# A change to a kernel

A Trainium2 kernel in raw Bass. Each change is traced through the code before it is run; then its result is given, and at the end why.

## The inputs

From the reference program:

~~~python
kernel_name = 'mk_adaln_ffn_d1_seqx_r8_fa4d2c'
_drawn_inputs = setup_inputs
def setup_inputs(seed: int=0):
    np.random.seed(seed)
    _w = jnp.asarray
    def _rec_inputs():
        import jax
        import jax.numpy as jnp
        _rk = jax.random.key(seed)
        x = -0.000125 + 0.9999 * jax.random.normal(jax.random.fold_in(_rk, 1), (128, 32, 512), jnp.float32)
        _lenS = 32 - jax.random.randint(jax.random.fold_in(_rk, 7), (128,), 0, max(1, 32 // 4) + 1, jnp.int32)
        _lenS2 = 32 - jax.random.randint(jax.random.fold_in(_rk, 8), (128,), 0, max(1, 32 // 4) + 1, jnp.int32)
        cond_128 = 0.0061147 + 1.02565 * jax.random.normal(jax.random.fold_in(_rk, 11), (128, 128), jnp.float32)
        fside_S_0 = -0.022604 + 0.987366 * jax.random.normal(jax.random.fold_in(_rk, 12), (32,), jnp.float32)
        return (x, cond_128, fside_S_0)
    x, cond_128, fside_S_0 = _rec_inputs()
    def _L0_cond_setup():
        import jax, jax.numpy as jnp
        import numpy as np
        from jax import lax
        N, C_IN, L = (32, 32, 512)
        C_OUT, K, GROUPS = (32, 9, 4)
        C_DIM, PAD, STRIDE = (128, 4, 1)
        key = jax.random.key(seed)
        k1, k2, k3, k4, k5 = jax.random.split(key, 5)
        x = jax.random.normal(k1, (N, C_IN, L), dtype=jnp.float32)
        c = jax.random.normal(k2, (N, C_DIM), dtype=jnp.float32)
        weight = jax.random.normal(k3, (C_OUT, C_IN // GROUPS, K), dtype=jnp.float32)
        c_weight = jax.random.normal(k4, (C_OUT, C_DIM), dtype=jnp.float32)
        bias = jax.random.normal(k5, (C_OUT,), dtype=jnp.float32)
        return {'x': x, 'c': c, 'weight': weight, 'c_weight': c_weight, 'bias': bias}
    _L0_cond_all = _L0_cond_setup()
    _L0_cond_in = {k: v for k, v in _L0_cond_all.items() if k in ('weight', 'c_weight')}
    del _L0_cond_all
    def _L0_ffn_setup():
        import jax, jax.numpy as jnp
        import numpy as np
        D = 512
        F = 1376
        B, S = (4, 256)
        key = jax.random.key(seed)
        k_x, k_g, k_u, k_d = jax.random.split(key, 4)
        scale = 0.02
        return {'x': jax.random.normal(k_x, (B, S, D), dtype=jnp.float32), 'W_gate': jax.random.normal(k_g, (F, D), dtype=jnp.float32) * scale, 'W_up': jax.random.normal(k_u, (F, D), dtype=jnp.float32) * scale, 'W_down': jax.random.normal(k_d, (D, F), dtype=jnp.float32) * scale}
    _L0_ffn_all = _L0_ffn_setup()
    _L0_ffn_in = {k: v for k, v in _L0_ffn_all.items() if k in ('W_gate', 'W_up', 'W_down')}
    del _L0_ffn_all
    return {'x': x, 'cond_128': cond_128, 'fside_S_0': fside_S_0, 'L0_cond_weight': _L0_cond_in['weight'], 'L0_cond_c_weight': _L0_cond_in['c_weight'], 'L0_ffn_W_gate': _L0_ffn_in['W_gate'], 'L0_ffn_W_up': _L0_ffn_in['W_up'], 'L0_ffn_W_down': _L0_ffn_in['W_down']}
def setup_inputs(seed=0):
    import zlib
    import numpy as np
    out = dict(_drawn_inputs(seed))
    spreads = {}
    factors = {}
    for name, (base, spread) in spreads.items():
        noise = np.random.default_rng([zlib.crc32(name.encode()), seed]).standard_normal(out[name].shape)
        drawn = base * np.exp(spread * noise) if base else spread * noise
        out[name] = jnp.asarray(drawn.astype(out[name].dtype))
    for name, factor in factors.items():
        out[name] = (out[name] * factor).astype(out[name].dtype)
    return out
~~~

## The kernel

This version passes the check below. Parts that the changes do not touch are left out, as marked.

~~~python
from contextlib import ExitStack
import concourse.bass as bass
from concourse import mybir
F32 = mybir.dt.float32
F32R = mybir.dt.float32r
BF16 = mybir.dt.bfloat16
ALU = mybir.AluOpType
ACT = mybir.ActivationFunctionType
P = 128
def adaln_ffn(nc, x, cond, bias, conv_w, ctx_w, w_gate, w_up, w_down, out):
    N, CH, L = x.shape
    _, CG, TAPS = conv_w.shape
    F = w_gate.shape[0]
    G = CH // CG
    PAD = TAPS // 2
    R = P // CG
    KC = L // P
    JJ = P // R
    WB = 4
    STEPS = L // R // WB
    TOK = WB * P
    OB = TOK // N
    FC = -(-F // P)
    HEAD_P = R - PAD
    HEAD0 = HEAD_P * CG
    HALO = TAPS - 1
    QN = HALO + R
    TB0 = (R - HALO) * CG
    ROW = L + PAD
    CPG = STEPS + 1
# ... lines 31 to 35 left out
    KINDS = 7
    RAW_A1, RAW_A2, K_S2, K_S1, K_S3, RAW_B2, K_S4 = range(KINDS)
# ... lines 38 to 49 left out
    NG = 3
    NNAT = 4
# ... lines 52 to 60 left out
    def down_at(g, f, half, part):
        return base(g) + PRODUCTS + 2 * f + part + (2 * FC if g == 0 and half == 1 else 0)
    TOTAL = base(G)
# ... lines 64 to 74 left out
    with ExitStack() as ctx:
        def sb(name, shape, dt=F32, stack=ctx):
            return stack.enter_context(nc.sbuf_tensor(name, shape, dt))
        def sem(name):
# ... lines 79 to 84 stand in the diff
        with ExitStack() as early:
            x_gate = sb("x_gate", [P, KC, P], F32, early)
            t_all = sb("t_all", [P, 4, 2, P], F32, early)
            up1 = sb("up1", [P, TOK], F32R, early)
            reorder = sb("reorder", [P, P], F32, early)
        g_hi = sb("g_hi", [P, NG, TOK], F32R)
        g_lo = sb("g_lo", [P, NG, TOK], F32R)
        stage = sb("stage", [P, KC, CG, P])
        mix = sb("mix", [P, 5, TOK])
        w_nat = sb("w_nat", [P, NNAT, ROW])
        xt_hi = sb("xt_hi", [P, (2 * WB + 1) * P], F32R)
        xt_lo = sb("xt_lo", [P, (2 * WB + 1) * P], F32R)
        x_in = sb("x_in", [P, CG, HALO + P + HALO])
        x_turn = sb("x_turn", [P, 2 * WB * P])
        win = sb("win", [P, JJ, P])
# ... lines 100 to 110 stand in the diff
        def paired(grp):
            return grp >= PAIRED
        def down_nat(f):
            return w_nat[:, (f + 2) % NDOWN, 0:L].rearrange("d (q f) -> d q f", q=KC)
        x_first = g_all[:, 0:KC - 1, :, :].rearrange("p i a t -> p i (a t)").rearrange("p i (c l) -> p i c l", c=CG)
        win_first = g_all[:, 3:3 + KC, :, :].rearrange("p i a t -> p i (a t)").rearrange("p i (w n) -> p i w n", w=JJ)
        s_first = {K_S1: g_all[:, 7, :, :], K_S2: g_all[:, 8, :, :], K_S3: g_all[:, 10, :, :], K_S4: g_all[:, 9, :, :]}
        blk_first = copy0.rearrange("n (b r c) -> n b r c", b=WB, r=R)
        res = g_all[:, 8:10, :, :].rearrange("p a b t -> p (a b) t")
        ctx_w_rep = res[:, 0, :].rearrange("d (g p o) -> d g p o", g=G, p=R)
        cond_nat = res[:, 1, 0:P]
        cond_t = res[:, 1, P:2 * P]
        ctx_w_nat = res[0:CH, 1, 256:384]
        conv_w_t = res[0:CG * TAPS, 1, 384:384 + 3 * CH // 2].bitcast(BF16).rearrange("k (a o) -> k a o", a=3)
        conv_w_nat = res[0:CH, 1, 432:432 + CG * TAPS]
        conv_w_rest = res[0:CG * TAPS, 2, 160:160 + 2 * CH].rearrange("k (a o) -> k a o", a=2)
        one = res[0:1, 2, 256:257]
        bias_col = res[:, 2, 448:448 + G]
# ... lines 129 to 133 left out
        banks = [ctx.enter_context(nc.psum_tensor(f"bank{n}", [P, TOK], F32)) for n in range(8)]
        chain_ps = (banks[0], banks[1])
        second_ps, third_ps = banks[2], banks[3]
        xt_ps, conv_ps, gate_ps, up_ps = banks[4:8]
        setup_a, setup_b = banks[1], banks[2]
# ... lines 139 to 144 left out
        consts = sem("consts")
        setup_t = sem("setup_t")
        ctx_w_ready = sem("ctx_w_ready")
        cond_ready = sem("cond_ready")
# ... lines 149 to 153 left out
        toep_done = sem("toep_done")
# ... lines 155 to 170 left out
        x_loaded = sem("x_loaded")
        x_blocked = sem("x_blocked")
        x_turned = sem("x_turned")
# ... lines 174 to 180 stand in the diff
        conv_out = sem("conv_out")
        staged = [sem(f"staged{i}") for i in range(KC)]
        s_done = {k: sem(f"s_done{k}") for k in (K_S1, K_S2, K_S3, K_S4)}
# ... lines 184 to 223 left out
        def slot_w(s, part, q, w):
            at = (2 * part + q) * P
            return ring[:, s % NS, at:at + w]
        def up1_w(part, q, w):
            at = (2 * part + q) * P
            return up1[:, at:at + w]
        def up1_half(part, w):
            return up1[:, 2 * part * P:2 * (part + 1) * P].rearrange("p (q f) -> p q f", q=2)[:, :, 0:w]
        def slot_half(s, part, w):
            return ring[:, s % NS, 2 * part * P:2 * (part + 1) * P].rearrange("p (q f) -> p q f", q=2)[:, :, 0:w]
# ... lines 234 to 241 left out
        def x_place(grp, i):
            return x_first[:, i - 1] if grp == 0 and i > 0 else x_in[:, :, HALO:HALO + P]
        def blocks(grp, k):
            return blk_first if grp == 0 and k % 2 == 1 else x_blk
        def copy_block(copy, grp, k):
            r0 = (k % 2) * WB * R
            copy(blocks(grp, k)[:, :, :, :], x_place(grp, k // 2)[:, :, r0:r0 + WB * R]
# ... lines 249 to 265 stand in the diff
            return ((w_hi, v_hi), (w_lo, v_hi), (w_hi, v_lo))
        def ahead(g, m):
            steps = (("split", RAW_A1), ("split", RAW_A2), ("split", RAW_B2), ("sum", K_S1), ("split", K_S1), ("sum", K_S3),
                     ("split", K_S3), ("sum", K_S2), ("split", K_S2), ("sum", K_S4), ("split", K_S4))
            n = m - (FC if g == 0 else 3)
            return steps[n] if g + 1 < G and 0 <= n < len(steps) else (None, None)
        def stage_window(queue, grp, i, w):
            queue.dma_start(stage[w * R:(w + 1) * R, i, :, :].rearrange("r o n -> r (o n)"), windows(grp, i)[:, w, :]
# ... lines 274 to 276 left out
        def _(sp):
            def load_x(grp, i):
                if grp > 0:
                    size = P + HALO if paired(grp) and i < KC - 1 else P
                    for quad in range(NB):
                        for c in range(CQ):
                            sp.dma_start(x_in[quad * QUAD:(quad + 1) * QUAD, c::CQ, HALO:HALO + size],
# ... lines 284 to 327 left out
            def stage_step(grp, k):
                sp.wait_ge(conv_out, CPG * grp + k + 2)
# ... lines 330 to 350 left out
            sp.wait_ge(conv_out, CPG - 1)
            for w in range(WB - 2):
                stage_window(sp, 0, KC - 1, w)
            sp.wait_ge(conv_out, CPG)
# ... lines 355 to 358 left out
            for g in range(G):
                if g > 0:
                    refill(product_at(g, 0, 0))
                for f in range(FC):
# ... lines 363 to 369 left out
                    if g + 1 < G and k in (1, 3, 5):
                        sp.wait_ge(x_turned, STEPS * (g + 1) + k + 1)
# ... lines 372 to 389 left out
                for m, (f, half) in enumerate(units(g)):
                    if g + 2 < G and m == (FC if g == 0 else 0):
                        sp.wait_ge(x_turned, STEPS * (g + 2))
# ... lines 393 to 399 left out
                    if g == 0 or half == 1:
                        for part in range(2):
                            refill(down_at(g, f, half, part))
# ... lines 403 to 407 left out
            for tt in range(2 * OB):
                sp.wait_ge(y_stored[tt], LD * G)
        @block.gpsimd
# ... lines 411 to 420 stand in the diff
            pool.affine_select(out=sel, in_=sel, compare_op=ALU.not_equal, fill=1.0, base=0,
                               pattern=[[-1, TAPS], [-TAPS, CG]], channel_multiplier=1).then_inc(consts, 1)
            def block_x(grp, k):
                pool.wait_ge(x_first_loaded[k // 2], LD)
                if k > 1:
                    pool.wait_ge(x_turned, k - 1)
# ... lines 427 to 441 left out
            def mix_t_lo(f):
                w = width(f)
                if f == 1:
                    pool.wait_ge(hc_done[K_S1], hc_count(0, 1))
# ... lines 446 to 450 left out
            def pad_x(grp):
                pool.wait_ge(x_turned, STEPS * grp + STEPS - 2)
                pool.memset(x_in[:, :, HALO + P:], 0.0).then_inc(x_padded, 1)
# ... lines 454 to 457 left out
            pool.tensor_copy(bias_rep.rearrange("a g (r o) -> a g r o", r=R),
                             bias_row.rearrange("a (g r o) -> a g r o", g=G, r=1).broadcast_to([1, G, R, CG])).then_inc(consts, 1)
            block_x(0, 1)
            block_x(0, 2)
            wrap(0)
            block_x(0, 3)
            block_x(0, 4)
# ... lines 465 to 471 stand in the diff
            mix_t(0)
            mix_t_lo(0)
            mix_h_first(0)
            mix_h_first(1)
            for g in range(G):
                for f in range(FC):
# ... lines 478 to 482 left out
                    if g + 1 < G and paired(g + 1) and f == STEPS - 1:
                        pad_x(g + 1)
        @block.tensor
        def _(pe):
            def keep_busy(*columns):
# ... lines 488 to 501 stand in the diff
            def ctx_products(groups):
# ... lines 503 to 509 stand in the diff
            def toep_products():
                pe.wait_ge(conv_w_ready, 1)
                for q in range(QN):
                    bank, at = (setup_a, setup_b)[q // (QN // 2)], (q % (QN // 2)) * CH
                    first = QN - 1 - q
                    for n in range(3):
                        mm = pe.matmul(bank[:, at:at + CH], select[:, first:first + R, :], conv_w_t[:, n, :],
                                       start=n == 0, stop=n == 2)
                mm.then_inc(toep_mm, 1)
            def turn_x(grp, k):
                if k == 0:
                    pe.wait_ge(x_blocked_first, 1)
                    pe.wait_ge(conv_w_ready, 1)
# ... lines 523 to 580 stand in the diff
            def turn_up(f):
                w = width(f)
                pe.wait_ge(nat_wrapped, 2 * f + 2)
# ... lines 584 to 587 left out
                for i in range(KC):
                    mm = pe.transpose(up_ps[:, i * P:i * P + w], w_nat[0:w, (2 * f + 1) % NNAT, PAD + i * P:PAD + (i + 1) * P], ident[0:w, 0:w])
                mm.then_inc(up_turned, 1)
            def down_bank(f):
                return gate_ps if f == 0 else (second_ps, chain_ps[1])[f % 2]
            def turn_down(f):
# ... lines 594 to 603 left out
                for q in range(KC):
                    mm = pe.transpose(down_bank(f)[0:w, q * P:(q + 1) * P], down_nat(f)[:, q, 0:w], ident[:])
                mm.then_inc(down_turned, 1)
            def product(g, f, kind):
                n, w, s = FC * g + f, width(f), product_at(g, f, kind)
                bank = (chain_ps[f % 2], second_ps, chain_ps[f % 2], third_ps, chain_ps[f % 2], chain_ps[f % 2], third_ps)[kind]
# ... lines 610 to 643 left out
                for q in range(2):
                    if f == (1 if g == 0 else 0):
                        pe.wait_ge(hc_done[kind], hc_count(g, q, kind))
                    for t, (wt, hv) in enumerate(terms(slot_w(s, 0, q, w), slot_w(s, 1, q, w), hc_hi[:, kind, q, :], hc_lo[:, kind, q, :])):
                        mm = pe.matmul(bank[0:w, :], wt, hv, start=fresh and q == 0 and t == 0, stop=q == 1 and t == 2,
                                       skip_group_check=not fresh)
                mm.then_inc(product_done[kind], 1)
            def plain(operand, weights, bank, half, q, done):
# ... lines 652 to 655 left out
                else:
                    w_hi, w_lo = (slot_w(product_at(0, 0, weights), part, q, w) for part in range(2))
                for t, (wt, hv) in enumerate(terms(w_hi, w_lo, hc_hi[:, operand, q, :], hc_lo[:, operand, q, :])):
                    mm = pe.matmul(bank[0:w, :], wt, hv, start=half == 0 and q == 0 and t == 0, stop=half == 1 and q == 1 and t == 2,
                                   skip_group_check=True)
                if q == 1 and done is not None:
# ... lines 662 to 668 stand in the diff
                    pe.wait_ge(conv_out, CPG - 1)
                    pe.wait_ge(w_made[K_S4], 1)
                plain(RAW_A1, None, third_ps, 0, q, product_done[5])
                plain(RAW_B1, RAW_A1, chain_ps[0], 0, q, product_done[0])
                if q == 0:
                    pe.wait_ge(conv_out, CPG)
                plain(RAW_B1, None, conv_ps, 0, q, product_done[4])
            def second_half(q):
# ... lines 677 to 679 left out
                plain(RAW_A2, K_S4, third_ps, 1, q, product_done[3])
                plain(RAW_B2, RAW_A2, chain_ps[0], 1, q, product_done[1])
                plain(RAW_B2, K_S4, conv_ps, 1, q, product_done[6])
            def down(g, m):
# ... lines 684 to 688 left out
                else:
                    for part in range(2):
                        s = down_at(g, f, half, part)
                        pe.wait_ge(slot_loaded[s % NS], LD * loads_in_slot(s))
                if f == 0 and half == 0:
                    if g > 0:
                        pe.wait_ge(y_added, 2 * OB * g)
                    else:
# ... lines 697 to 703 stand in the diff
                    if g == 0:
                        pe.wait_ge(down_made, FC)
                wd_hi, wd_lo = (ring[0:w, down_at(g, f, half, part) % NS, :] for part in range(2))
                for tt in range(OB):
                    at = slice(tt * P, (tt + 1) * P)
                    hi, lo = g_hi[0:w, u % NG, at], g_lo[0:w, u % NG, at]
                    for t, (gs, wd) in enumerate(((hi, wd_hi), (hi, wd_lo), (lo, wd_hi))):
                        mm = pe.matmul(acc(half, tt)[:], gs, wd, start=f == 0 and t == 0, stop=f == FC - 1 and t == 2)
                    if f == FC - 1 and tt < OB - 1:
                        mm.then_inc(y_done, 1)
                mm.then_inc(down_done, 1)
            turn_conv_w()
            keep_busy(P, P, P)
            toep_products()
# ... lines 718 to 731 stand in the diff
                    turn_gate(0)
                if k == 2:
                    turn_up(0)
# ... lines 735 to 742 left out
            for g in range(G):
                conv = g + 1 < G
# ... lines 745 to 781 left out
        def _(act):
            def hi(dst, src):
                return act.activation(dst, src, ACT.Copy)
            def split_toep(grp):
                if grp == 0:
                    act.wait_ge(toep_done, 2)
                else:
                    act.wait_ge(conv_done, CPG * grp)
                if grp == 1:
                    act.wait_ge(toep_mm, 2)
                    hi(toep[:, 1:G, HALO:2 * HALO, :], xt_ps[:, 0:(G - 1) * HALF].rearrange("p (g q o) -> p g q o", g=G - 1, o=CG)).then_inc(toep_done, 1)
                    act.wait_ge(toep_done, 3)
                if paired(grp):
                    for at in (0, P):
# ... lines 796 to 803 stand in the diff
                last = hi(xt_hi[:, 0:2 * WB * P], x_turn[:])
# ... lines 805 to 819 stand in the diff
                    act.wait_ge(used, count)
                    act.wait_ge(slot_stored[s % NS], LD * made_in_slot(s - NS))
            def w_raw(f, kind, src):
                s = product_at(0, f, kind)
                take_slot(s)
                hi(slot_half(s, 0, width(f)), src).then_inc(w_hi_done, 1)
            def w_mixed(f, kind):
# ... lines 827 to 829 left out
                hi(slot_half(s, 0, width(f)), t_all[:, T_OF[kind], :, 0:width(f)]).then_inc(w_hi_done, 1)
            def prepare(f, part):
                w = width(f)
                if part == 0:
# ... lines 834 to 837 left out
                    hi(x_gate[:, :, 0:w], gate_ps[:].rearrange("p (i f) -> p i f", i=KC)[:, :, 0:w]).then_inc(gate_kept, 1)
# ... lines 839 to 852 left out
            def split_down(f):
# ... lines 854 to 857 left out
                bank = gate_ps if f == 0 else (second_ps, chain_ps[1])[f % 2]
                hi(ring[0:w, down_at(0, f, 0, 0) % NS, :], bank[0:w, :]).then_inc(down_hi_done, 1)
            def split_h(g, kind, q):
# ... lines 861 to 867 left out
                elif kind >= K_S1:
                    act.wait_ge(conv_done, CPG)
                elif kind == K_S2:
                    act.wait_ge(product_done[4], 1)
                hi(dst, src).then_inc(hc_hi_done[kind], 1)
            def split_b1(q):
                act.wait_ge(staged[q], STAGED)
                hi(hc_part(hc_hi, RAW_B1, q), staged_at(1, 0, q)).then_inc(hc_hi_done[RAW_B1], 1)
# ... lines 876 to 881 left out
            def copy_chain(n, f, kind):
                done, to, copied = {0: (product_done[0], copy0, copied0), 2: (product_done[2], copy2, copied2),
# ... lines 884 to 893 left out
                hi(to[0:w], chain_ps[f % 2][0:w, :]).then_inc(copied, 1)
# ... lines 895 to 903 left out
            def split_g(g, m):
# ... lines 905 to 914 left out
                hi(g_hi[0:w, u % NG, :], g_all[0:w, f, half, :]).then_inc(g_hi_done, 1)
            def keep_ctx(n, groups):
                act.wait_ge(ctx_mm, n + 1)
                for g in groups:
                    last = act.activation(ctxb[:, g, :], ctx_bank(g)[:, g * P:(g + 1) * P], ACT.Identity, bias=bias_col[:, g:g + 1])
                last.then_inc(ctx_done, 1)
# ... lines 921 to 942 stand in the diff
                    split_h(0, RAW_A1, k - 6)
                    split_b1(k - 6)
                if k == 6:
                    keep_ctx(2, range(1, G))
            act.wait_ge(conv_out, CPG - 1)
            for w in range(WB - 2, WB):
                stage_window(act, 0, KC - 1, w)
            act.wait_ge(conv_out, CPG)
            for w in range(JJ - 2, JJ):
# ... lines 952 to 961 left out
            for kind in (K_S1, K_S2):
# ... lines 963 to 967 left out
            for g in range(G):
                conv = g + 1 < G
                if g > 0:
                    copy_chain(FC * g, 0, 0)
                for f in range(1 if g == 0 else 0, FC):
                    n, k = FC * g + f, f - lag(g)
                    more = g == 0 and f + 1 < FC
                    last = f == FC - 1
                    if more:
                        prepare(f + 1, 0)
# ... lines 978 to 985 stand in the diff
                            split_down(0)
                    copy_chain(n, f, 2)
                    silu_a(n, f)
                    if conv and 0 <= k < STEPS and not more:
                        split_pairs(g + 1, k)
                    if last:
# ... lines 992 to 995 left out
                    if g == 0 and k == 0:
                        split_toep(1)
# ... lines 998 to 1000 left out
                    if conv and 0 <= k < STEPS and more:
# ... lines 1002 to 1018 left out
        def _(dve):
            def lo(dst, src, hi_part):
                return dve.tensor_tensor(dst, src, hi_part.bitcast(F32), ALU.subtract)
            def copy_ctx_w():
                dve.wait_ge(ctx_mm, 1)
                dve.tensor_copy(ctx_w_rep, up_ps[:, 0:CH].rearrange("d (g a o) -> d g a o", g=G, a=1)
                                .broadcast_to([P, G, R, CG])).then_inc(ctx_w_ready, 1)
            def split_conv_w():
                dve.wait_ge(setup_t, 1)
                for n in range(3):
                    rest = xt_ps[0:CG * TAPS, 0:CH] if n == 0 else conv_w_rest[:, n - 1, :]
                    last = dve.tensor_copy(conv_w_t[:, n, :], rest)
                    if n < 2:
                        last.then_inc(setup_t, 1)
# ... lines 1033 to 1035 left out
                last.then_inc(conv_w_ready, 1)
            def read_toep():
                dve.wait_ge(toep_mm, 1)
                q0 = QN // 2
# ... lines 1040 to 1071 stand in the diff
                for half in range(2 if paired(grp) else 1):
                    at = l0 + half * HALO
                    last = dve.transpose(x_turn[:, half * WB * P:(half + 1) * WB * P],
# ... lines 1075 to 1092 stand in the diff
                lo(slot_half(s, 1, w), src, slot_half(s, 0, w)).then_inc(w_made[kind], 1)
            def prepare(f, part):
                w = width(f)
                up = up_ps[:].rearrange("p (i f) -> p i f", i=KC)
                if part == 0:
                    w_lo(f, RAW_A1, x_gate[:, 0:2, 0:w])
                    w_lo(f, RAW_A2, x_gate[:, 2:4, 0:w])
                elif part == 1:
                    if f == 0:
                        dve.wait_ge(w_hi_done, w_hi_count(f, K_S4))
                        lo(up1_half(1, w), up[:, 0:2, 0:w], up1_half(0, w))
                    w_lo(f, K_S4, up[:, 2:4, 0:w])
                    if f > 0:
                        dve.wait_ge(w_made[K_S1], f)
# ... lines 1107 to 1112 left out
                elif f in BY_VECTOR:
                    w_lo(f, K_S1, t_all[:, T1, :, 0:w])
                    w_lo(f, K_S2, t_all[:, T2, :, 0:w])
            def split_down(f):
                w = width(f)
                dve.wait_ge(down_hi_done, f + 1)
                bank = gate_ps if f == 0 else (second_ps, chain_ps[1])[f % 2]
# ... lines 1120 to 1133 stand in the diff
                if k % 2 == 0 and grp > 0:
                    dve.wait_ge(staged[(i - 1) % KC], STAGED * (grp if i == 0 else grp + 1))
# ... lines 1136 to 1145 stand in the diff
                last.then_inc(conv_out, 1)
            def read_pairs(grp, k):
                i = k // 2
                if k % 2 == 0:
                    dve.wait_ge(staged[(i - 1) % KC], STAGED * (grp if i == 0 else grp + 1))
                dve.wait_ge(conv_done, CPG * grp + k + 2)
                lower, upper = slice(0, HALF), slice(HALF, P)
                halves = ((conv_ps, lower, upper), (xt_ps, upper, lower))
                w0 = k % 2 * WB
                to = [windows(grp, i)[mine, w0:w0 + WB, :] for _, mine, _ in halves]
                for n, (bank, mine, other) in enumerate(halves):
                    dve.tensor_tensor(to[n], bank[other, :].rearrange("p (w n) -> p w n", w=WB),
                                      ctxb[other, grp:grp + 1, :].broadcast_to([HALF, WB, P]), ALU.add).then_inc(conv_lo_out, 1)
                for n, (bank, mine, other) in enumerate(halves):
                    dve.wait_ge(conv_lo_out, (2 * STEPS + 2) * (grp - PAIRED) + 2 * k + n + 2)
                    last = dve.tensor_tensor(to[n], bank[mine, :].rearrange("p (w n) -> p w n", w=WB), to[n], ALU.add)
                if k == STEPS - 1:
                    last.then_inc(conv_lo_out, 1)
                    dve.wait_ge(conv_lo_out, (2 * STEPS + 2) * (grp - PAIRED + 1))
                    last = dve.tensor_copy(windows(grp, i)[HEAD0:P, JJ - 1, :], head[HEAD0:P, :])
                last.then_inc(conv_out, 1)
            def mix_h_first(kind, q):
                a1, a2, b1, b2 = (staged_at(half, side, q) for half in range(2) for side in range(2))
                s = {k: by_channel(s_first[k][:, q, :]) for k in s_first}
                if kind == K_S1:
                    dve.wait_ge(staged[q], STAGED)
                    dve.wait_ge(staged[2 + q], STAGED)
                    dve.tensor_tensor(s[K_S1], b1, b2, ALU.add).then_inc(s_done[K_S1], 1)
                elif kind == K_S2:
                    dve.wait_ge(ctx_mm, 3)
                    dve.wait_ge(s_done[K_S1], q + 1)
                    dve.tensor_tensor(s[K_S2], s[K_S1], a1, ALU.subtract).then_inc(s_done[K_S2], 1)
# ... lines 1178 to 1181 left out
            def mix_h(g, kind, q):
                a1, a2, b1, b2 = (staged_at(half, side, q) for half in range(2) for side in range(2))
                if kind == K_S1:
                    dve.wait_ge(staged[q], STAGED * (g + 1))
                    dve.wait_ge(hc_done[RAW_B2], hc_count(g, q))
                    dve.tensor_tensor(b2, b1, b2, ALU.add).then_inc(s_done[K_S1], 1)
                elif kind == K_S3:
                    dve.wait_ge(staged[q], STAGED * (g + 1))
                    dve.wait_ge(s_done[K_S1], hc_count(g, q))
# ... lines 1191 to 1199 left out
            def split_h(g, kind, q):
                dve.wait_ge(hc_hi_done[kind], hc_count(g, q, kind))
                lo(hc_part(hc_lo, kind, q), hc_source(g, kind, q), hc_part(hc_hi, kind, q)).then_inc(hc_done[kind], 1)
            def split_b1(q):
                dve.wait_ge(hc_hi_done[RAW_B1], q + 1)
                lo(hc_part(hc_lo, RAW_B1, q), staged_at(1, 0, q), hc_part(hc_hi, RAW_B1, q)).then_inc(hc_done[RAW_B1], 1)
# ... lines 1206 to 1217 left out
            def up_b(n, f):
                dve.wait_ge(copied4, n)
                w = width(f)
                dve.tensor_tensor(copy4[0:w], third_ps[0:w, :], copy4[0:w], ALU.add).then_inc(up_b_done, 1)
            def up_a(n, f):
                dve.wait_ge(product_done[6], n + 1)
                w = width(f)
                dve.tensor_tensor(copy2[0:w], third_ps[0:w, :], copy2[0:w], ALU.add).then_inc(up_a_done, 1)
# ... lines 1226 to 1237 left out
            def split_g(g, m):
# ... lines 1239 to 1241 left out
                lo(g_lo[0:w, u % NG, :], g_all[0:w, f, half, :], g_hi[0:w, u % NG, :]).then_inc(g_lo_done, 1)
            def add_residual(g, half):
                for tt in range(OB):
                    at = half * OB + tt
                    dve.wait_ge(res_loaded[at], LD * (g + 1))
                    if tt < OB - 1:
                        dve.wait_ge(y_done, 2 * (OB - 1) * g + (OB - 1) * half + tt + 1)
                    else:
                        dve.wait_ge(down_done, UNITS * g + units(g).index((FC - 1, half)) + 1)
# ... lines 1251 to 1264 stand in the diff
                    split_b1(0)
                read_conv(0, k)
                if 1 <= k <= 3:
# ... lines 1268 to 1279 left out
            for kind in (K_S1, K_S2):
# ... lines 1281 to 1287 left out
            for g in range(G):
                conv = g + 1 < G
                for f in range(1 if g == 0 else 0, FC):
                    n, k = FC * g + f, f - lag(g)
                    more = g == 0 and f + 1 < FC
                    last = f == FC - 1
# ... lines 1294 to 1364 left out
~~~

## The check

Each version is built for the chip and then run in the instruction-level simulator with its race detector on. The run must end, and the outputs must be finite and agree with the reference within bounds. A version can fail by a data race, a semaphore race, a deadlock, NaN or inf, wrong values, a read of memory that it has not written, or a refusal by the build. The simulator fills memory that was never written with NaN and refuses most reads of bytes that still belong to an earlier tile.

## Change 1, to the kernel above

~~~diff
--- before.py
+++ after.py
@@ -79,6 +79,9 @@
             return ctx.enter_context(nc.semaphore(name))
         saved = nc.dram_tensor("saved", [SAVED, P, TOK], F32, kind="Internal").ap()
         g_all = sb("g_all", [P, FC, 2, TOK])
+        with ExitStack() as early:
+            sb("hc_ahead", [P, K_S1, 2, TOK], F32, early)
+            xt_first = sb("xt_first", [P, STEPS * WB * P], F32, early)
         hc_hi = sb("hc_hi", [P, KINDS, 2, TOK], F32R)
         hc_lo = sb("hc_lo", [P, KINDS, 2, TOK], F32R)
         ring = sb("ring", [P, NS, TOK], F32R)
@@ -100,11 +103,11 @@
         head = sb("head", [P, P])
         ctxb = sb("ctxb", [P, G, P])
         toep = sb("toep", [P, G, QN, CG])
-        conv_t = sb("conv_t", [P, 4 * P], F32R)
+        conv_t = sb("conv_t", [P, 3 * P // 2], F32R)
         ident = sb("ident", [P, P])
         copy0, copy2, copy4, act_a, act_b = (mix[:, n, :] for n in range(5))
         x_blk = x_turn[:, 0:WB * P].rearrange("n (b r c) -> n b r c", b=WB, r=R)
-        ta_hi, ta_lo, tb_hi, tb_lo = (conv_t[:, n * P:(n + 1) * P] for n in range(4))
+        t_here, t_behind = toep[:, 0, HALO:QN, :], x_turn[:, WB * P:(WB + 1) * P]
         PAIRED = 1
         HALF = P // 2
         pair_even, pair_odd = conv_t[:, 0:P], conv_t[:, HALF:HALF + P]
@@ -174,7 +177,7 @@
         x_padded = sem("x_padded")
         conv_lo_out = sem("conv_lo_out")
         xt_hi_done = sem("xt_hi_done")
-        xt_lo_done = sem("xt_lo_done")
+        xt_done = sem("xt_done")
         t_hi_done = sem("t_hi_done")
         t_lo_done = sem("t_lo_done")
         conv_done = sem("conv_done")
@@ -249,17 +252,13 @@
                  .rearrange("n c (b r) -> n b r c", r=R)).then_inc(x_blocked_first if grp == 0 and k == 0 else x_blocked, 1)
         QUAD = 32
         NB, CQ = P // QUAD, CG // (P // QUAD)
-        def x_split_from(grp, k):
-            return xt_bank(grp, k)[:] if grp == 0 else x_turn[:, 0:WB * P]
-        def xt_at(grp, k):
-            return (k if grp == 0 else k % 2) * WB * P
-        xt_first = [part[:, K_S1:, :, :].rearrange("p k q t -> p (k q t)") for part in (hc_hi, hc_lo)]
-        def xt(grp):
-            return xt_first if grp == 0 else (xt_hi[:], xt_lo[:])
+        xt = (xt_hi[:], xt_lo[:])
         def xt_bank(grp, k):
             return chain_ps[0] if grp == 0 and k % 2 == 1 else xt_ps
-        def conv_bank(grp, k):
-            return third_ps if grp == 0 and k % 2 == 0 else conv_ps
+        def conv_bank(k):
+            return third_ps if k % 2 == 0 else conv_ps
+        def head_bank(grp):
+            return gate_ps[:, 2 * P:3 * P] if grp == 0 else conv_ps[:, 0:P]
         def windows(grp, i):
             return win_first[:, i] if grp == 0 else win
         def terms(w_hi, w_lo, v_hi, v_lo):
@@ -411,10 +410,9 @@
         def _(pool):
             pool.memset(ident[:], 0.0).then_inc(consts, 1)
             pool.memset(select_f32, 0.0).then_inc(consts, 1)
-            pool.memset(tb_hi[:, 0:TB0].bitcast(F32), 0.0).then_inc(consts, 1)
-            pool.memset(tb_lo[:, 0:TB0].bitcast(F32), 0.0).then_inc(consts, 1)
+            pool.memset(t_behind[:, 0:TB0], 0.0).then_inc(consts, 1)
             pool.memset(one, 1.0).then_inc(consts, 1)
-            pool.wait_ge(consts, 5)
+            pool.wait_ge(consts, 4)
             pool.affine_select(out=ident[:], in_=ident[:], compare_op=ALU.not_equal, fill=1.0, base=0,
                                pattern=[[-1, P]], channel_multiplier=1).then_inc(consts, 1)
             sel = select[:, R - 1:R - 1 + TAPS, :]
@@ -465,7 +463,7 @@
             block_x(0, 5)
             block_x(0, 6)
             block_x(0, 7)
-            pool.wait_ge(consts, 8)
+            pool.wait_ge(consts, 7)
             pool.tensor_copy(reorder[:].rearrange("p (m r) -> p m r", r=R), ident[:].rearrange("p (r m) -> p m r", r=R)).then_inc(consts, 1)
             pool.memset(x_in[:, :, 0:HALO], 0.0).then_inc(consts, 1)
             wrap(1)
@@ -488,14 +486,14 @@
                 for n in columns:
                     pe.matmul(third_ps[:, 0:n], ident[:], ident[:, 0:n], start=True, stop=True)
             def turn_conv_w():
-                pe.wait_ge(consts, 7)
+                pe.wait_ge(consts, 6)
                 pe.wait_ge(small_in, LD)
                 pe.transpose(xt_ps[0:CG * TAPS, 0:CH], conv_w_nat, ident[0:CH, 0:CH]).then_inc(setup_t, 1)
             def turn_ctx():
                 pe.wait_ge(ctx_in, 2 * LD)
                 pe.transpose(up_ps[:, 0:CH], ctx_w_nat, ident[0:CH, 0:CH])
                 pe.transpose(gate_ps[:, 0:P], cond_nat, ident[:])
-                pe.wait_ge(consts, 8)
+                pe.wait_ge(consts, 7)
                 for g in range(G):
                     mm = pe.matmul(gate_ps[:, P + g:P + g + 1], bias_rep[:, g, :], one, start=True, stop=True, skip_group_check=True)
                 mm.then_inc(ctx_mm, 1)
@@ -503,7 +501,7 @@
                 pe.wait_ge(ctx_w_ready, 1)
                 pe.wait_ge(cond_ready, 1)
                 if groups[0] > 0:
-                    pe.wait_ge(t_lo_done, 1)
+                    pe.wait_ge(toep_done, 2)
                 for g in groups:
                     mm = pe.matmul(ctx_bank(g)[:, g * P:(g + 1) * P], ctx_w_rep[:, g, :, :], cond_t, start=True, stop=True)
                 mm.then_inc(ctx_mm, 1)
@@ -523,58 +521,58 @@
                 else:
                     pe.wait_ge(x_blocked, k)
                 if k > 1:
-                    pe.wait_ge(xt_lo_done, k - 1)
+                    pe.wait_ge(xt_done, max(k - 1, 2))
                 for b in range(WB):
                     mm = pe.transpose(xt_bank(grp, k)[:, b * P:(b + 1) * P], blocks(grp, k)[:, b, :, :], ident[:])
                 mm.then_inc(x_turned, 1)
             def reorder_toep():
                 pe.wait_ge(toep_done, 2)
-                pe.wait_ge(consts, 9)
-                pe.wait_ge(xt_lo_done, STEPS)
+                pe.wait_ge(consts, 8)
+                pe.wait_ge(xt_done, STEPS)
                 for grp in range(1, G):
                     mm = pe.matmul(xt_ps[:, (grp - 1) * HALF:grp * HALF], reorder[:], toep[:, grp, HALO:2 * HALO, :], start=True, stop=True)
                 mm.then_inc(toep_mm, 1)
             def conv_head(grp):
+                if grp == 0:
+                    pe.wait_ge(cond_ready, 1)
+                    pe.matmul(head_bank(0), t_behind, xt_first[:, 0:P], start=True, stop=True, skip_group_check=True).then_inc(conv_done, 1)
+                    return
                 if grp > 1:
                     pe.wait_ge(y_added, 2 * OB * (grp - 1))
-                pe.wait_ge(t_lo_done, grp + 1)
-                pe.wait_ge(xt_lo_done, STEPS * grp + 1)
+                pe.wait_ge(t_lo_done, grp)
+                pe.wait_ge(xt_done, STEPS * grp + 1)
                 if grp == 1:
                     pe.wait_ge(g_done[1], 1)
-                elif grp > 1:
+                else:
                     pe.wait_ge(conv_out, CPG * grp)
-                if paired(grp):
-                    for n, v in enumerate(xt(grp)):
-                        mm = pe.matmul(conv_ps[:, 0:P], pair_odd, v[:, 2 * WB * P:], start=n == 0, stop=n == 1)
-                else:
-                    for n, (t, v) in enumerate(terms(tb_hi, tb_lo, *xt(grp))):
-                        mm = pe.matmul(conv_ps[:, 0:P], t[:], v[:, 0:P], start=n == 0, stop=n == 2)
+                for n, v in enumerate(xt):
+                    mm = pe.matmul(head_bank(grp), pair_odd, v[:, 2 * WB * P:], start=n == 0, stop=n == 1)
                 mm.then_inc(conv_done, 1)
             def paired_step(grp, k):
-                pe.wait_ge(xt_lo_done, STEPS * grp + k + 1)
+                pe.wait_ge(xt_done, STEPS * grp + k + 1)
                 pe.wait_ge(conv_out, CPG * grp + k + 1)
                 for half, (bank, t) in enumerate(((conv_ps, pair_even), (xt_ps, pair_odd))):
-                    for n, v in enumerate(xt(grp)):
+                    for n, v in enumerate(xt):
                         mm = pe.matmul(bank[:], t, v[:, half * WB * P:(half + 1) * WB * P], start=n == 0, stop=n == 1)
                 mm.then_inc(conv_done, 1)
-            def conv_step(grp, k):
-                bank = conv_bank(grp, k)
-                if grp > 0 or k > 0:
-                    pe.wait_ge(conv_out, CPG * grp + k + (grp > 0))
-                at = xt_at(grp, k)
-                for n, (t, v) in enumerate(terms(ta_hi, ta_lo, *xt(grp))):
-                    pe.matmul(bank[:], t[:], v[:, at:at + WB * P], start=n == 0, stop=False)
+            def conv_step(k):
+                if k > 1:
+                    pe.wait_ge(conv_out, k)
+                else:
+                    pe.wait_ge(t_hi_done, 1)
+                    pe.wait_ge(xt_done, 2)
+                at = k * WB * P
+                pe.matmul(conv_bank(k)[:], t_here, xt_first[:, at:at + WB * P], start=True, stop=False)
                 cols = (WB if k < STEPS - 1 else WB - 1) * P
-                pe.wait_ge(xt_hi_done, STEPS * grp + min(k + 2, STEPS))
-                pe.wait_ge(xt_lo_done, STEPS * grp + min(k + 2, STEPS))
-                for n, (t, v) in enumerate(terms(tb_hi, tb_lo, *xt(grp))):
-                    mm = pe.matmul(bank[:, 0:cols], t[:], v[:, at + P:at + P + cols], start=False, stop=n == 2)
-                mm.then_inc(conv_done, 1)
+                pe.wait_ge(xt_done, min(k + 2, STEPS))
+                pe.matmul(conv_bank(k)[:, 0:cols], t_behind, xt_first[:, at + P:at + P + cols], start=False, stop=True).then_inc(conv_done, 1)
             def turn_gate(f):
                 w = width(f)
                 pe.wait_ge(nat_wrapped, 2 * f + 1)
                 if f > 0:
                     pe.wait_ge(gate_kept, f)
+                else:
+                    pe.wait_ge(conv_out, 1)
                 for i in range(KC):
                     mm = pe.transpose(gate_ps[:, i * P:i * P + w], w_nat[0:w, 2 * f % NNAT, PAD + i * P:PAD + (i + 1) * P], ident[0:w, 0:w])
                 mm.then_inc(gate_turned, 1)
@@ -662,7 +660,7 @@
                     mm.then_inc(done, 1)
             def first_half(q):
                 if q == 0:
-                    pe.wait_ge(t_lo_done, 1)
+                    pe.wait_ge(toep_done, 2)
                     pe.wait_ge(w_made[RAW_A1], 1)
                 plain(RAW_A1, RAW_A1, second_ps, 0, q, None)
                 if q == 0:
@@ -697,7 +695,7 @@
                         pe.wait_ge(t_done[T2], FC)
                     if g + 1 < G:
                         pe.wait_ge(conv_out, CPG * (g + 2))
-                        pe.wait_ge(xt_lo_done, STEPS * (g + 2))
+                        pe.wait_ge(xt_done, STEPS * (g + 2))
                 elif f == 0:
                     pe.wait_ge(g_done[0], FC * (g + 1))
                     pe.wait_ge(silu_b_done, FC * (g + 1))
@@ -718,14 +716,14 @@
             turn_ctx()
             turn_x(0, 0)
             turn_x(0, 1)
-            keep_busy(HALF)
-            ctx_products((0,))
-            conv_head(0)
             turn_x(0, 2)
             for k in range(STEPS):
                 if k == 4:
                     ctx_products(range(1, G))
-                conv_step(0, k)
+                conv_step(k)
+                if k == 0:
+                    conv_head(0)
+                    ctx_products((0,))
                 if k + 3 < STEPS:
                     turn_x(0, k + 3)
                 if k == 1:
@@ -796,8 +794,7 @@
                         last = hi(conv_t[:, at:at + HALF], toep[:, grp:grp + 1, HALO:2 * HALO, :])
                     last.then_inc(t_hi_done, 1)
                     return
-                hi(ta_hi[:], toep[:, grp:grp + 1, HALO:QN, :])
-                hi(tb_hi[:, TB0:P], toep[:, grp:grp + 1, 0:HALO, :]).then_inc(t_hi_done, 1)
+                hi(t_behind[:, TB0:P], toep[:, grp:grp + 1, 0:HALO, :]).then_inc(t_hi_done, 1)
             def split_pairs(grp, k):
                 act.wait_ge(conv_done, CPG * grp + (k + 1 if k > 0 else 0))
                 act.wait_ge(x_turned, STEPS * grp + k + 1)
@@ -805,15 +802,9 @@
                 if k == 0:
                     last = hi(xt_hi[:, 2 * WB * P:], head[:])
                 last.then_inc(xt_hi_done, 1)
-            def split_x(grp, k):
-                if grp > 0:
-                    act.wait_ge(conv_done, CPG * grp + (k if k >= 2 else 0))
-                act.wait_ge(x_turned, STEPS * grp + k + 1)
-                at = xt_at(grp, k)
-                last = hi(xt(grp)[0][:, at:at + WB * P], x_split_from(grp, k))
-                if grp > 0 and k % 2 == 0 and k > 0:
-                    last = hi(xt_hi[:, 2 * WB * P:], x_turn[:, 0:P])
-                last.then_inc(xt_hi_done, 1)
+            def keep_x(k):
+                act.wait_ge(x_turned, k + 1)
+                hi(xt_first[:, k * WB * P:(k + 1) * WB * P], xt_bank(0, k)[:]).then_inc(xt_done, 1)
             def take_slot(s):
                 if s >= NS:
                     used, count = last_use(s - NS)
@@ -921,22 +912,22 @@
             act.dma_start(ctx_w_nat, ctx_w).then_inc(ctx_in, LD)
             act.dma_start(cond_nat, cond).then_inc(ctx_in, LD)
             act.dma_start(bias_row, bias.rearrange("(a o) -> a o", a=1)).then_inc(bias_loaded, LD)
-            act.wait_ge(consts, 7)
+            act.wait_ge(consts, 6)
             act.activation(head[0:1, 0:1], ident[0:1, 0:1], ACT.Silu)
             act.wait_ge(x_first_loaded[0], LD)
             copy_block(hi, 0, 0)
             act.wait_ge(toep_mm, 1)
             hi(toep[:, :, 0:QN // 2, :], setup_a[:, 0:QN // 2 * CH].rearrange("p (q g o) -> p g q o", g=G, o=CG)).then_inc(toep_done, 1)
             split_toep(0)
-            split_x(0, 0)
+            keep_x(0)
             act.wait_ge(ctx_mm, 1)
             hi(bias_col, gate_ps[:, P:P + G])
             hi(cond_t, gate_ps[:, 0:P]).then_inc(cond_ready, 1)
-            split_x(0, 1)
-            keep_ctx(1, (0,))
             for k in range(STEPS):
                 if k + 2 < STEPS:
-                    split_x(0, k + 2)
+                    if k == 1:
+                        keep_ctx(1, (0,))
+                    keep_x(k + 2)
                 if 1 <= k <= 4:
                     prepare(0, k - 1)
                 if k >= 6:
@@ -978,8 +969,6 @@
                         prepare(f + 1, 1)
                     if conv and k == 0 and g > 0:
                         split_toep(g + 1)
-                    if conv and 0 <= k < STEPS and not paired(g + 1):
-                        split_x(g + 1, k)
                     if last:
                         split_g(g, 0)
                         if g == 0:
@@ -1040,32 +1029,22 @@
                 dve.tensor_copy(toep[:, :, q0:QN, :], setup_b[:, 0:q0 * CH].rearrange("p (q g o) -> p g q o", g=G, o=CG)
                                 ).then_inc(toep_done, 1)
             def split_toep(grp):
-                if grp == 0:
-                    dve.wait_ge(toep_done, 2)
                 dve.wait_ge(t_hi_done, grp + 1)
-                t = [part[:].rearrange("p (q o) -> p q o", o=CG) for part in (ta_lo, ta_hi, tb_lo, tb_hi)]
-                if grp == 0:
-                    q0 = QN // 2
-                    in_bank = [part[:, 0:q0 * CH].rearrange("p (q g o) -> p g q o", g=G, o=CG)[:, grp, :, :] for part in (setup_a, setup_b)]
-                    lo(t[0][:, 0:q0 - HALO, :], in_bank[0][:, HALO:q0, :], t[1][:, 0:q0 - HALO, :])
-                    lo(t[0][:, q0 - HALO:, :], in_bank[1][:, :, :], t[1][:, q0 - HALO:, :])
-                    lo(t[2][:, R - HALO:, :], in_bank[0][:, 0:HALO, :], t[3][:, R - HALO:, :]).then_inc(t_lo_done, 1)
-                elif paired(grp):
-                    part = [conv_t[:, at:at + HALF].rearrange("p (q o) -> p q o", o=CG) for at in (0, HALF)]
-                    lo(part[1], toep[:, grp, HALO:2 * HALO, :], part[0]).then_inc(t_lo_done, 1)
-                else:
-                    lo(t[0], toep[:, grp, HALO:QN, :], t[1])
-                    lo(t[2][:, R - HALO:, :], toep[:, grp, 0:HALO, :], t[3][:, R - HALO:, :]).then_inc(t_lo_done, 1)
+                part = [conv_t[:, at:at + HALF].rearrange("p (q o) -> p q o", o=CG) for at in (0, HALF)]
+                lo(part[1], toep[:, grp, HALO:2 * HALO, :], part[0]).then_inc(t_lo_done, 1)
+            def keep_x(k):
+                dve.wait_ge(x_turned, k + 1)
+                dve.tensor_copy(xt_first[:, k * WB * P:(k + 1) * WB * P], xt_bank(0, k)[:]).then_inc(xt_done, 1)
             def turn_x(grp, k):
                 dve.wait_ge(x_loaded, LD * CG * (KC * (grp - 1) + k // 2 + 1))
                 if grp == 1 and k == 0:
                     dve.wait_ge(x_turned, STEPS)
                 else:
-                    dve.wait_ge(xt_lo_done, STEPS * grp + k)
+                    dve.wait_ge(xt_done, STEPS * grp + k)
                 l0 = HALO + k % 2 * WB * R
                 if paired(grp):
                     if k == 0:
-                        dve.wait_ge(consts, 10)
+                        dve.wait_ge(consts, 9)
                         dve.transpose(head[:], x_in[:, :, 0:R].rearrange("p m (w r) -> p w m r", r=R))
                     if k == STEPS - 1:
                         dve.wait_ge(x_padded, grp - PAIRED + 1)
@@ -1075,18 +1054,11 @@
                                          x_in[:, :, at:at + WB * R].rearrange("p m (w r) -> p w m r", r=R))
                 last.then_inc(x_turned, 1)
             def split_pairs(grp, k):
-                dve.wait_ge(xt_hi_done, STEPS * grp + k + 1)
+                dve.wait_ge(xt_hi_done, STEPS * (grp - 1) + k + 1)
                 last = lo(xt_lo[:, 0:2 * WB * P], x_turn[:], xt_hi[:, 0:2 * WB * P])
                 if k == 0:
                     last = lo(xt_lo[:, 2 * WB * P:], head[:], xt_hi[:, 2 * WB * P:])
-                last.then_inc(xt_lo_done, 1)
-            def split_x(grp, k):
-                dve.wait_ge(xt_hi_done, STEPS * grp + k + 1)
-                at = xt_at(grp, k)
-                last = lo(xt(grp)[1][:, at:at + WB * P], x_split_from(grp, k), xt(grp)[0][:, at:at + WB * P])
-                if grp > 0 and k % 2 == 0 and k > 0:
-                    last = lo(xt_lo[:, 2 * WB * P:], x_turn[:, 0:P], xt_hi[:, 2 * WB * P:])
-                last.then_inc(xt_lo_done, 1)
+                last.then_inc(xt_done, 1)
             def w_lo(f, kind, src):
                 s, w = product_at(0, f, kind), width(f)
                 dve.wait_ge(w_hi_done, w_hi_count(f, kind))
@@ -1120,14 +1092,14 @@
                 lo(ring[0:w, down_at(0, f, 0, 1) % NS, :], bank[0:w, :], ring[0:w, down_at(0, f, 0, 0) % NS, :]).then_inc(down_made, 1)
             def read_head(grp):
                 dve.wait_ge(ctx_done, 1 if grp == 0 else 2)
-                dve.wait_ge(conv_done, CPG * grp + 1)
+                dve.wait_ge(conv_done, CPG * grp + (1 if paired(grp) else 2))
                 if paired(grp):
                     rows = slice(HEAD0 - HALF, HALF)
                     dve.tensor_tensor(head[HEAD0:P, :], conv_ps[rows, 0:P], ctxb[rows, grp, :], ALU.add).then_inc(conv_lo_out, 1)
                     dve.wait_ge(conv_lo_out, (2 * STEPS + 2) * (grp - PAIRED) + 1)
                     dve.tensor_tensor(head[HEAD0:P, :], conv_ps[HEAD0:P, 0:P], head[HEAD0:P, :], ALU.add).then_inc(conv_out, 1)
                     return
-                dve.tensor_tensor(head[HEAD0:P, :], conv_ps[HEAD0:P, 0:P], ctxb[HEAD0:P, grp, :],
+                dve.tensor_tensor(head[HEAD0:P, :], head_bank(0)[HEAD0:P, :], ctxb[HEAD0:P, grp, :],
                                   ALU.add).then_inc(conv_out, 1)
             def read_conv(grp, k):
                 i = k // 2
@@ -1136,10 +1108,10 @@
                 dve.wait_ge(conv_done, CPG * grp + k + 2)
                 to = windows(grp, i)
                 w0, n = (k % 2) * WB, WB if k < STEPS - 1 else WB - 1
-                last = dve.tensor_tensor(to[:, w0:w0 + n, :], conv_bank(grp, k)[:, 0:n * P].rearrange("p (w n) -> p w n", w=n),
+                last = dve.tensor_tensor(to[:, w0:w0 + n, :], conv_bank(k)[:, 0:n * P].rearrange("p (w n) -> p w n", w=n),
                                          ctxb[:, grp:grp + 1, :].broadcast_to([P, n, P]), ALU.add)
                 if k == STEPS - 1:
-                    dve.tensor_tensor(to[0:HEAD0, JJ - 1, :], conv_bank(grp, k)[0:HEAD0, n * P:(n + 1) * P],
+                    dve.tensor_tensor(to[0:HEAD0, JJ - 1, :], conv_bank(k)[0:HEAD0, n * P:(n + 1) * P],
                                       ctxb[0:HEAD0, grp, :], ALU.add)
                     dve.wait_ge(conv_out, CPG * grp + 1)
                     last = dve.tensor_copy(to[HEAD0:P, JJ - 1, :], head[HEAD0:P, :])
@@ -1251,14 +1223,10 @@
                     dve.tensor_tensor(res_at(at), acc(half, tt)[:], res_at(at), ALU.add).then_inc(y_added, 1)
             split_conv_w()
             read_toep()
+            keep_x(1)
             copy_ctx_w()
-            split_toep(0)
-            split_x(0, 0)
-            split_x(0, 1)
             read_head(0)
             for k in range(STEPS):
-                if k + 2 < STEPS:
-                    split_x(0, k + 2)
                 if k == STEPS - 2:
                     split_h(0, RAW_A1, 0)
                 if k == STEPS - 1:
~~~

### Trace

1. Hunks in order.
   - Allocation: `hc_ahead` and `xt_first` are allocated under an early stack, before `hc_hi`.
   - `conv_t` shrinks from 512 to 192 columns. `t_here` views `toep`; `t_behind` views `x_turn[:, 512:640]`.
   - Semaphores: `xt_lo_done` becomes `xt_done`.
   - Helpers: `x_split_from` and `xt_at` go. `conv_bank(k)` alternates third_ps/conv_ps. `head_bank(0)` is `gate_ps[:, 256:384]`.
   - Pool: one memset replaces two, and the `consts` waits drop by one.
   - PE: waits in turn_x, reorder_toep, conv_head, conv_step, turn_gate, first_half, down and ctx_products. The order is now step 0, head, ctx.
   - ACT: `split_toep`, `keep_x` for `split_x`, and a later `keep_ctx(1, (0,))`.
   - DVE: `split_toep` for group 0 goes, `keep_x(1)` is new, `split_pairs` counts change, and read_head changes bank and count for group 0.

2. Space and aliasing. P=128, CG=8, R=16, HALO=8, QN=24, TOK=512, STEPS=8, WB=4. `hc_ahead` is 3·2·512 = 3072 words and `xt_first` is 8·512 = 4096. The sum is 7168 = 7·2·512, exactly `hc_hi`. So `xt_first` lies on kinds 3 to 6, the same bytes as the old hi part. Does ACT write kinds ≥ K_S1 too early? `elif kind >= K_S1: act.wait_ge(conv_done, CPG)` waits for all nine group-0 increments. RAW_B1's index is left out, but the old hi part had the same addresses and the ACT call at k=6 has not moved. SBUF use falls by 1280 bytes.

3. `conv_t` width. `pair_even` is columns 0:64 and 64:128; `pair_odd` is 64:192. ACT writes 0:64 and 128:192 (`for at in (0, P)`, width HALF), and DVE writes 64:128. All 192 columns are written and nothing printed reaches beyond.

4. `consts`. Increments: ident, select, t_behind, one = 4; two affine_selects = 6; bias_rep = 7; reorder = 8; x_in = 9. Waits: pool 4, ACT and turn_conv_w 6, turn_ctx and the reorder copy 7, reorder_toep 8, DVE turn_x 9. Each count agrees.

5. Who writes the stationary operands?
   - `t_here` is toep group 0, rows 8:24, or 128 contiguous F32 words. ACT writes rows 0:12 and DVE rows 12:24, each incrementing `toep_done`. ACT waits for 2 before `t_hi_done`, and `pe.wait_ge(t_hi_done, 1)` carries both to PE.
   - `t_behind` columns 0:64 come from the pool memset, which PE has waited for through `consts`. Columns 64:128 come from ACT under `t_hi_done`.
   - Both operands and `xt_first` are F32, so no F32R pairing arises. A three-dimensional stationary operand is already used through `select[:, first:first+R, :]`.

6. Could anything overwrite `t_behind`? `x_blk` is x_turn columns 0:512, so group-0 blocking misses it. DVE `turn_x(1, 0)` writes columns 512:1024 and waits only `x_turned` 8, which arrives before conv_step(7) reads `t_behind`. Its call is left out. It also writes the whole of `head[:]`, and `read_conv(0, 7)` copies `head[HEAD0:P]` into the window. For the passing code to give right values, the call must follow read_conv(0, 7) in DVE's stream. That read waits `conv_done` 9, so every matmul using `t_behind` is complete. The question closes on that line.

7. `xt_done`. ACT keeps block 0 and DVE block 1; ACT keeps 2 to 7. Is any wait ambiguous? The smallest value waited for is 2, and it needs both first increments. The third needs `x_turned` 3, thus turn_x(2), thus `xt_done >= 2`. So 3 to 8 come from ACT alone, in order. Group 1's increments come from DVE after `xt_hi_done`, which ACT raises after `conv_done` 9, hence after all eight. No wait can be met by the wrong increments.

8. Transposed banks. turn_x(2) overwrites xt_ps (block 0) and turn_x(3) chain_ps[0] (block 1); both wait for 2. turn_x(4) waits for 3, so block 2 is kept. turn_x(7) waits for 6, so block 5 is kept. DVE's read of bank 0 and ACT's of bank 4 are therefore over before PE writes again.

9. conv_step data.
   - k=0 reads blocks 0 and 1 (columns 0:512, then 128:640) after `xt_done` 2.
   - k=3 reads columns 1536:2048, then 1664:2176, after 5.
   - k=7 reads 3584:4096, then 3712:4096, after 8.
   - Banks: k=0 third_ps, k=1 conv_ps, with no earlier reader to wait for since the head has left conv_ps. k=2 waits `conv_out` 2, meaning head plus read_conv(0, 0), the reader of third_ps. k=7 waits 7, which is read_conv(0, 5).
   
   The start matmul covers all 512 columns, so the later accumulation of 384 or 512 finds its bits set.

10. The head in gate_ps. It waits `cond_ready`, which follows ACT's reads of bias_col and cond_t there, and x block 0 through step 0's waits. Step 0 raises `conv_done` to 1 and the head to 2; step k gives k+2 for k ≥ 1. `read_head` waits 2 and `read_conv(0, 0)` also 2, so both find their data. Does a later PE write meet DVE's read of bank 6? `turn_gate(0)` now waits `conv_out` 1, which is read_head itself. ctx_products((0,)) may use gate_ps or another bank (`ctx_bank` is left out). If it is gate_ps, read_head waits `ctx_done` 1, which follows that matmul and ACT's read of it. The Trainium skill's PSUM page says a start clears written bits and not data, so the finished head would survive. No collision shows.

11. up_ps, if it holds ctx group 0: turn_up(0) comes after conv_step(2), which waits `conv_out` 2, hence `ctx_done`. For groups 1 and up and for first_half, `toep_done` 2 replaces `t_lo_done` because DVE no longer reads setup banks after read_toep. chain_ps[0] in first_half follows conv_step(6)'s `xt_done` 8 on PE.

12. Deadlock test of the start.
   - PE: turn_ctx, turn_x 0, 1, then turn_x(2) waiting for ACT keep_x(0) and DVE keep_x(1).
   - DVE reaches keep_x(1) after read_toep and needs only `x_turned` 2. Its `copy_ctx_w` follows, with `ctx_mm` 1 already raised.
   - ACT passes split_toep, keep_x(0) and cond_t, then keep_x(2).
   - PE runs step 0, head and ctx_products((0,)). ACT at k=1 does keep_ctx, so DVE read_head gives `conv_out` 1, and PE passes turn_gate(0). ACT's keep_ctx stands before prepare(0, 0), which needs that gate turn.
   
   There is no cycle.

13. Group 1 counters. `t_lo_done` is now 1 for group 1 and conv_head waits `grp`. `t_hi_done` still reaches grp+1. `xt_hi_done` starts at zero for group 1, and DVE waits `STEPS * (grp - 1) + k + 1`. Every printed use agrees.

14. The new products use plain F32 instead of three F32R terms, so accuracy should not fall. The riskiest access is `t_behind` inside x_turn, closed by the shared `head` ordering and `conv_done` 9. No fault was found. The forecast is a pass, with the remaining doubt in left-out lines that might hold old counts.

Verdict before the run: it passes the check (chance of passing: 85 in 100).

### Result

The version passed the check.

## Why change 1 passed

A near version failed with a data race:

~~~text
PsumBankConflict: PSUM bank conflict (core 0): PE WRITE(bank6) and the earlier Activation READ(bank6) both use PSUM bank 6, partitions 0-31, and nothing orders them: the earlier instruction is Activation instruction #10 and engine PE is only synchronized with Activation instructions through #8.
Prior Instruction I-6151 : ACT Activation out=[dt.float32@g_all_set+8832:[[11264, 128], [1, 128]]] in=[dt.float32@bank6_set:[[512, 128], [1, 128]], 0, 1, 0] func=ActivationFunctionType.Copy  update:S[cond_ready]++1
[cut]
~~~

From that version to this one:

~~~diff
--- before.py
+++ after.py
@@ -535,6 +535,5 @@
             def conv_head(grp):
                 if grp == 0:
-                    pe.wait_ge(t_hi_done, 1)
-                    pe.wait_ge(xt_done, 2)
+                    pe.wait_ge(cond_ready, 1)
                     pe.matmul(head_bank(0), t_behind, xt_first[:, 0:P], start=True, stop=True, skip_group_check=True).then_inc(conv_done, 1)
                     return
@@ -560,4 +559,7 @@
                 if k > 1:
                     pe.wait_ge(conv_out, k)
+                else:
+                    pe.wait_ge(t_hi_done, 1)
+                    pe.wait_ge(xt_done, 2)
                 at = k * WB * P
                 pe.matmul(conv_bank(k)[:], t_here, xt_first[:, at:at + WB * P], start=True, stop=False)
@@ -715,5 +717,4 @@
             turn_x(0, 0)
             turn_x(0, 1)
-            conv_head(0)
             turn_x(0, 2)
             for k in range(STEPS):
@@ -722,4 +723,5 @@
                 conv_step(k)
                 if k == 0:
+                    conv_head(0)
                     ctx_products((0,))
                 if k + 3 < STEPS:
@@ -1091,5 +1093,5 @@
             def read_head(grp):
                 dve.wait_ge(ctx_done, 1 if grp == 0 else 2)
-                dve.wait_ge(conv_done, CPG * grp + 1)
+                dve.wait_ge(conv_done, CPG * grp + (1 if paired(grp) else 2))
                 if paired(grp):
                     rows = slice(HEAD0 - HALF, HALF)
~~~

The easiest break was the head product in group 0. It now writes `gate_ps[:, 2 * P:3 * P]`, and `gate_ps` is bank 6 of `banks[4:8]`. ACT still reads that bank after `act.wait_ge(ctx_mm, 1)`: first `hi(bias_col, ...)`, then `hi(cond_t, gate_ps[:, 0:P]).then_inc(cond_ready, 1)`. The columns differ, but the bank and partitions coincide.

In the near version the head waited for `t_hi_done` 1 and `xt_done` 2. ACT raises both its parts, in `split_toep(0)` and `keep_x(0)`, before those reads. The message says exactly this: PE is synchronized with ACT only through #8, while the reader is #10, the instruction that updates `cond_ready`.

`pe.wait_ge(cond_ready, 1)` closes it, since both reads precede that increment on ACT. The Trainium skill's PSUM page gives the rule: guard by bank × quadrant, not by address.

The other edits follow. The head runs after `conv_step(0)`, which took over the two dropped waits. The head's increment is thus the second on `conv_done`, and `read_head` waits for 2 in group 0. On the far side, `pe.wait_ge(conv_out, 1)` holds `turn_gate(0)` until DVE has read the head.

On a chip. No chip run of this version is shown, and a pass in the simulator leaves that open.

The trace in hindsight. Step 10 decided it: it named `cond_ready` as following ACT's reads of `bias_col` and `cond_t` in `gate_ps`, and the `cond_t` read is the one in the near version's message. One detail of step 6 is inexact: `turn_x(1, 0)` does not wait "only `x_turned` 8", since its printed lines also wait for `x_loaded` and for `consts` 9; the step's conclusion rests on `read_conv(0, 7)` and does not change. The counts hold on recount: 7168 words, `consts` 4, 6, 7, 8, 9, `conv_done` 2 for the head.

Step 14 called `t_behind` the riskiest access; the near run points to bank 6 instead. Steps 2, 6, 10 and 11 leaned on left-out lines: the index of RAW_B1, the call of `turn_x(1, 0)`, `ctx_bank`, and the place of `first_half`. The pass leaves no fault in them that the check could see, without printing them.

To carry over. When a matmul output moves into other columns of a PSUM bank, list every engine's access to that whole bank and check that the new wait is raised after the last of them, not by an earlier instruction of the same engine.
